# A change to a kernel

A Trainium2 kernel in raw Bass. Each change is traced through the code before it is run; then its result is given, and at the end why.

## The inputs

From the reference program:

~~~python
kernel_name = 'mk_gps_d1_gnn_r8_f167b3'
~~~

The reference program's inputs, by name, type and shape:

~~~text
x: float32 [1250, 768]
src: int32 [41250]
dst: int32 [41250]
L0_gnn_t: float32 []
L0_gnn_W1: float32 [768, 1536]
L0_gnn_b1: float32 [1536]
L0_gnn_bn_gamma: float32 [1536]
L0_gnn_bn_beta: float32 [1536]
L0_gnn_bn_mean: float32 [1536]
L0_gnn_bn_var: float32 [1536]
L0_gnn_W2: float32 [1536, 768]
L0_gnn_b2: float32 [768]
L0_mix_Wq: float32 [768, 768]
L0_mix_Wk: float32 [768, 768]
L0_mix_Wv: float32 [768, 768]
L0_mix_Wo: float32 [768, 768]
L0_mix_proj: float32 [256, 64]
L0_ffn_router_w: float32 [768, 8]
L0_ffn_router_b: float32 [8]
L0_ffn_w1: float32 [8, 768, 256]
L0_ffn_w2: float32 [8, 768, 256]
L0_ffn_w3: float32 [8, 256, 768]
~~~

## The kernel

This version passes the check below. Parts that the changes do not touch are left out, as marked.

~~~python
import concourse.bass as bass
from concourse import mybir
from contextlib import ExitStack
F32, F32R = mybir.dt.float32, mybir.dt.float32r
BF16, FP16, I32 = mybir.dt.bfloat16, mybir.dt.float16, mybir.dt.int32
ALU = mybir.AluOpType
ACT = mybir.ActivationFunctionType
X_AXIS = mybir.AxisListType.X
class Chain:
    def __init__(self, eng, sem):
        self.eng, self.sem, self.start, self.n = eng, sem, 0, 0
    def at(self, start):
        self.start, self.n = start, 0
    def __call__(self, ins):
        self.n += 1
        ins.then_inc(self.sem, 1)
        self.eng.wait_ge(self.sem, self.start + self.n)
def build(nc, x, src, dst, t, W1, b1, gamma, beta, mean, var, W2, b2, Wq, Wk, Wv, Wo, proj,
          router_w, router_b, w1, w2, w3, out):
    N, D = x.shape
    P = 125
    BLK = N // P
    PAIRS = BLK // 2
    K = D // 128
    M, DH = proj.shape
# ... lines 26 to 30 left out
    BANKS = [(0, 512), (512, 1024), (1024, N)]
    E = src.shape[0]
    ET = 324
    GT = 4
    EG = ET // GT
# ... lines 36 to 38 left out
    HALF = D // 2
    NE, _, FH = w1.shape
    FC = FH // 128
    SB = 17
    SLOTS = SB * 128
# ... lines 44 to 47 left out
    with ctx:
        def sem(name):
            return ctx.enter_context(nc.semaphore(name))
        def sems(name, n):
            return [sem(f"{name}{i}") for i in range(n)]
        ARENA = 212800
        arena = ctx.enter_context(nc.sbuf_tensor("arena", [128, ARENA], mybir.dt.uint8))
        base_off = nc.sbuf_base - ARENA
        def at(name, shape, dt, off):
            size = 2 if dt in (BF16, FP16) else 4
            for n in shape[1:]:
                size *= n
            assert off % 32 == 0 and off + size <= ARENA, (name, off, size)
            return nc.alloc_sbuf_tensor_at(name, shape, dt, offset=base_off + off)
# ... lines 62 to 72 left out
        O_X = 15360
        O_T = O_X + 60032
        O_V = O_T + 30720
        O_C = O_V + 33024
        O_W = O_C + 60064
        const = Region(0, O_X)
        ident = const("ident", [128, 128], F32)
        ones = const("ones", [128, 128], F32)
# ... lines 81 to 88 left out
        kmax = const("kmax", [128, BLK, 2], F32)
# ... lines 90 to 92 left out
        vsum = const("vsum", [128, 2, DH + 1], F32)
# ... lines 94 to 96 left out
        qmx = const("qmx", [128, 2, 2], F32)
        qbias = const("qbias", [128, 2, 2], F32)
# ... lines 99 to 105 stand in the diff
        gidx = const("gidx", [16, EG, GT], F32)
        blo = const("blo", [16, 1], F32)
# ... lines 108 to 111 left out
        limi = const("limi", [1, 32], I32)
# ... lines 113 to 121 left out
        logit = const("logit", [128, BLK, NE], F32)
        prob = const("prob", [128, BLK], F32)
# ... lines 124 to 133 left out
        idxy = const("idxy", [128, BLK], I32)
        tok = const("tok", [128, SB], I32)
# ... lines 136 to 155 left out
        V = r_v("V", [128, BLK, 2, DH + 1], F32)
        r_c = Region(O_C, O_W)
        KTh = r_c("KTh", [128, N], F32R)
        KTl = r_c("KTl", [128, N], F32R)
        QTh = r_c("QTh", [128, N], F32R)
        QTl = r_c("QTl", [128, N], F32R)
        VT = r_c("VT", [128, N], F32)
        sq = r_c("sq", [128, N], F32)
        kp = r_c("kp", [128, 2, BLK, M], F32)
        att = r_c("att", [128, BLK, 128], F32)
        r_w = Region(O_W, ARENA)
        qe = r_w("qe", [128, 2, 2, M], F32)
        qpT = r_w("qpT", [128, 2, 2, 2, P], F32)
        ctxs = r_w("ctxs", [128, 2, 2, DH + 1], F32)
        projh = r_w("projh", [128, 2 * M], F32R)
        projl = r_w("projl", [128, 2 * M], F32R)
        CT = at("CT", [128, BLK, N], F32R, O_C)
# ... lines 173 to 179 stand in the diff
        woraw = r_v("woraw", [128, K, HALF], F32)
        atth = at("atth", [128, 2, K, P], F32R, O_C + 50016)
        attl = at("attl", [128, 2, K, P], F32R, O_W)
        rtile = at("rtile", [128, 2, HALF], F32, O_W + 8192)
        r_t = Region(O_T, O_C)
# ... lines 185 to 188 left out
        r_w = Region(O_W, ARENA)
# ... lines 190 to 201 left out
        x1 = at("x1", [128, BLK, D], F32, O_T + 12288)
# ... lines 203 to 220 left out
        r_f = Region(O_T + 49152, ARENA)
# ... lines 222 to 224 left out
        w12l[1] = r_f("w12l1", [128, K, 2 * FH], F32R)
        w3h[1] = r_f("w3h1", [128, FC, D], F32R)
        w3l[1] = r_f("w3l1", [128, FC, D], F32R)
        xg = r_f("xg", [128, 2, D], F32)
        xgh = r_f("xgh", [128, 2, K, 128], F32R)
        xgl = r_f("xgl", [128, 2, K, 128], F32R)
        gate = r_f("gate", [128, FH], F32)
        hid = r_f("hid", [128, FH], F32)
# ... lines 233 to 242 stand in the diff
        res_d = nc.dram_tensor("res_scratch", (N, D), F32).ap()
        def blocks(ap):
            return ap.rearrange("(b p) d -> p b d", p=P)
        x_b, xn_b, res_b = blocks(x), blocks(xn_d), blocks(res_d)
        tok_d = nc.dram_tensor("token_of_slot", (SLOTS, 1), I32).ap()
        xn2_d = nc.dram_tensor("xn2_scratch", (N, D), F32).ap()
        y_d = nc.dram_tensor("expert_out_scratch", (SLOTS, D), BF16).ap()
        def cols_by_k(w):
            return w.rearrange("(k p) n -> p k n", p=128)
        s_x = sems("s_x", PAIRS)
# ... lines 253 to 256 left out
        s_prd = sem("s_prd")
# ... lines 258 to 265 left out
        s_xst = sems("s_xst", 2)
        s_rst = sems("s_rst", 2)
# ... lines 268 to 276 left out
        s_kl = sem("s_kl")
# ... lines 278 to 280 left out
        s_qh = sem("s_qh")
        s_ql = sem("s_ql")
        s_kd = sem("s_kd")
# ... lines 284 to 290 left out
        s_ke = sem("s_ke")
# ... lines 292 to 295 left out
        s_cx = sem("s_cx")
        s_cxs = sem("s_cxs")
        s_qdg = sem("s_qdg")
        s_qd = sem("s_qd")
# ... lines 300 to 308 left out
        s_pad = sem("s_pad")
# ... lines 310 to 315 stand in the diff
        s_ct = sem("s_ct")
# ... lines 317 to 323 left out
        s_rl = sems("s_rl", 2)
        s_ro = sem("s_ro")
        s_rs = sems("s_rs", 2)
        s_ml = sems("s_ml", 2)
# ... lines 328 to 338 left out
        s_w1r = sems("s_w1r", 2)
# ... lines 340 to 343 left out
        s_w2r = sems("s_w2r", 2)
# ... lines 345 to 349 left out
        s_r2l = sems("s_r2l", 2)
        s_r2 = sem("s_r2")
        s_r2s = sems("s_r2s", 2)
# ... lines 353 to 356 left out
        s_xn2s = sems("s_xn2s", 2)
        s_x2t = sem("s_x2t")
# ... lines 359 to 371 stand in the diff
        s_fl = sem("s_fl")
        s_f3h = sem("s_f3h")
        s_f3 = sem("s_f3")
        s_g = sems("s_g", 2)
# ... lines 376 to 383 left out
        s_hl = sem("s_hl")
# ... lines 385 to 394 stand in the diff
            for i in range(PAIRS):
# ... lines 396 to 408 left out
            with sp.Fori(0, HP) as j:
                sp.wait_ge(s_wsp, j + 1)
                for n, w in enumerate((Wk, Wv, Wq)):
                    sp.dma_start(wraw[:, n], cols_by_k(w)[:, :, bass.ds(j * 128, 128)]).then_inc(s_wl, 16)
            sp.wait_ge(s_cst, 16)
            sp.dma_start(tok_d.rearrange("(p b) o -> p (b o)", b=SB), zeros[:, 0:2 * SB].bitcast(I32)).then_inc(s_rw, 16)
            sp.dma_start(rw[:], router_w.rearrange("(k p) e -> p k e", p=128)).then_inc(s_rw, 16)
            sp.dma_start(rb[:], router_b.rearrange("(a e) -> a e", a=1)).then_inc(s_rw, 16)
            for i in range(2):
                sp.wait_ge(s_rst[i], 32 * PAIRS)
# ... lines 419 to 428 left out
            for n in range(2 * BLK):
                h, b = n // BLK, n % BLK
                if n == 1:
                    sp.wait_ge(s_wol, 1)
                    sp.dma_start(woraw[:], cols_by_k(Wo)[:, :, HALF:D]).then_inc(s_wor, 16)
                residual(n + 1, rtile, s_rl, s_rs)
                sp.wait_ge(s_ro, n + 1)
                sp.dma_start(res_b[:, b, HALF * h:HALF * h + HALF], rtile[0:P, n % 2]).then_inc(s_rs[n % 2], 16)
            for i in range(2):
                sp.wait_ge(s_xst[i], 32 * PAIRS)
# ... lines 439 to 453 left out
            for i in range(2):
                sp.wait_ge(s_rs[i], 16 * BLK)
# ... lines 456 to 461 left out
            for n in range(2 * BLK):
# ... lines 463 to 467 left out
                elif n + 1 < 2 * BLK:
                    sp.wait_ge(s_r2, n)
                    sp.dma_start(rtile2[0:P, (n + 1) % 2], res_b[:, b + 1, HALF:D]).then_inc(s_r2l[(n + 1) % 2], 16)
# ... lines 471 to 475 left out
                if n == BLK:
# ... lines 477 to 479 left out
                    sp.dma_start(x1[0:P, :, 0:HALF], res_b[:, :, 0:HALF]).then_inc(s_x1l, 16)
# ... lines 481 to 483 left out
            def load_expert(n, u, again=True):
# ... lines 485 to 487 left out
                sp.dma_start(w12raw[u][:, :, 0:FH], w1[bass.ds(e, 1)].rearrange("a (k p) h -> p (a k) h", p=128)).then_inc(s_fr[u], 16)
                sp.dma_start(w12raw[u][:, :, FH:2 * FH], w2[bass.ds(e, 1)].rearrange("a (k p) h -> p (a k) h", p=128)).then_inc(s_fr[u], 16)
                if again:
                    sp.wait_ge(s_f3, n - 1)
                sp.dma_start(w3raw[u][:], w3[bass.ds(e, 1)].rearrange("a (k p) h -> p (a k) h", p=128)).then_inc(s_f3r[u], 16)
# ... lines 493 to 498 left out
            for b in range(BLK):
                sp.wait_ge(s_fin, b + 1)
                sp.dma_start(blocks(out)[0:112, b], x1[0:112, b]).then_inc(s_out, 16)
                sp.dma_start(blocks(out)[112:P, b], x1[112:P, b]).then_inc(s_out, 16)
            sp.wait_ge(s_out, 32 * BLK)
        @block.gpsimd
        def _(pool):
            chain = Chain(pool, c_pool)
            nc.gpsimd.memset(ident[:], 0.0).then_inc(c_pool, 1)
            nc.gpsimd.memset(ones[:], 1.0).then_inc(c_pool, 1)
            nc.gpsimd.iota(iota[:], [[1, N]], base=0, channel_multiplier=0, allow_small_or_imprecise_dtypes=True).then_inc(s_cst, 1)
            nc.gpsimd.iota(gidx[:], [[1, EG], [0, GT]], base=0, channel_multiplier=0, allow_small_or_imprecise_dtypes=True).then_inc(s_cst, 1)
            nc.gpsimd.iota(blo[:], [[0, 1]], base=0, channel_multiplier=P, allow_small_or_imprecise_dtypes=True).then_inc(s_cst, 1)
            nc.gpsimd.memset(zeros[:], 0.0).then_inc(s_cst, 1)
            nc.gpsimd.iota(k128[:], [[128, SB]], base=0, channel_multiplier=0, allow_small_or_imprecise_dtypes=True).then_inc(s_cst, 1)
            nc.gpsimd.iota(upto[:], [[1, SB]], base=0, channel_multiplier=0, allow_small_or_imprecise_dtypes=True).then_inc(s_cst, 1)
            nc.gpsimd.iota(down[:], [[-1, NE]], base=NE, channel_multiplier=0, allow_small_or_imprecise_dtypes=True).then_inc(s_cst, 1)
            nc.gpsimd.iota(tokid[:], [[P, BLK]], base=0, channel_multiplier=1).then_inc(s_cst, 1)
            nc.gpsimd.memset(eps5[:], 1e-5).then_inc(s_cst, 1)
            nc.gpsimd.memset(vsum[:, :, DH:DH + 1], RATIO * EPS * BLK).then_inc(s_cst, 1)
# ... lines 519 to 554 left out
            pool.wait_ge(s_route, SLOTS_D)
            for b in range(BLK):
# ... lines 557 to 566 stand in the diff
                        pool.wait_ge(s_gt, n - 1)
                    nc.gpsimd.indirect_dma_start(out=xg[:, n % 2, :], out_offset=None, in_=xn2_d,
                                                 in_offset=bass.IndirectOffsetOnAxis(ap=tok[:, n:n + 1], axis=0)).then_inc(s_g[n % 2], 16)
            gather(0)
            for n in range(SB):
                u = n % 2
                gather(n + 1)
                pool.wait_ge(s_f3h, n + 1)
                nc.gpsimd.tensor_tensor(w3l[u][:], w3raw[u][:], w3h[u][:].bitcast(F32), ALU.subtract).then_inc(s_f3, 1)
# ... lines 576 to 585 stand in the diff
            for dup in range(2):
                act.dma_start(praw[:, :, 64 * dup:64 * dup + 64], proj.rearrange("(c p) d -> p c d", p=128)).then_inc(s_par, 16)
# ... lines 588 to 591 left out
            def deviation(h):
                act.wait_ge(s_var, PAIRS * (h + 1))
                nc.scalar.activation(stdev[0:P, PAIRS * h:PAIRS * (h + 1)], meanvar[0:P, PAIRS * h:PAIRS * (h + 1), 1],
                                     ACT.Sqrt, bias=eps5[0:P, :]).then_inc(s_sd, 1)
# ... lines 596 to 604 left out
            for b in range(BLK):
                if b == PAIRS:
                    deviation(1)
                    act.wait_ge(s_pre, BN_ROWS)
                    nc.scalar.activation(bns[:, 0, :], bank(7)[:, 3 * HC:4 * HC], ACT.Sqrt, bias=eps5[:]).then_inc(s_bnv, 1)
# ... lines 610 to 621 left out
            for i in range(2):
                act.wait_ge(s_xst[i], 32 * PAIRS)
                act.wait_ge(s_rst[i], 32 * PAIRS)
            def norm2(b):
                act.wait_ge(s_v2, b + 1)
                nc.scalar.activation(sd2[0:P, b:b + 1], mv2[0:P, b, 1:2], ACT.Sqrt, bias=eps5[0:P, :]).then_inc(s_sd2, 1)
# ... lines 628 to 635 left out
            with act.Fori(0, HP) as j:
                act.wait_ge(s_vps, 3 * j + 3)
                nc.scalar.activation(VT[:], PA[:, 0:N], ACT.Copy).then_inc(s_vt, 1)
                for n, (c0, c1) in enumerate(BANKS):
                    act.wait_ge(s_kps, 3 * j + n + 1)
                    nc.scalar.activation(KTh[:, c0:c1], PB[:, c0:c1], ACT.Copy)
                    nc.scalar.activation(sq[:, c0:c1], PB[:, c0:c1], ACT.Square).then_inc(s_kh, 1)
# ... lines 643 to 649 stand in the diff
                for n, (c0, c1) in enumerate(BANKS):
                    act.wait_ge(s_qps, 3 * j + n + 1)
                    nc.scalar.activation(QTh[:, c0:c1], PB[:, c0:c1], ACT.Copy)
                    nc.scalar.activation(sq[:, c0:c1], PB[:, c0:c1], ACT.Square).then_inc(s_qh, 1)
                    if n == 1:
                        act.wait_ge(s_stc, j + 1)
                        for a in range(2):
                            ins = nc.scalar.activation(kfac[0:P, :, a], kexp[0:P, :, a], ACT.Exp, bias=nstab[0:P, a:a + 1])
                        ins.then_inc(s_kf, 1)
                def put_attT(b):
                    act.wait_ge(s_aT, BLK * j + b + 1)
                    nc.scalar.activation(attT[:, bass.ds(j, 1), P * b:P * b + P],
                                         bank(4 + b % 2)[:, 0:P].rearrange("p (a n) -> p a n", a=1),
                                         ACT.Copy).then_inc(s_as, 1)
                for u in range(BLK):
                    act.wait_ge(s_qb, BLK * j + u + 1)
                    if u >= 2:
                        act.wait_ge(s_qt, BLK * j + u - 1)
                    for a in range(2):
# ... lines 669 to 675 stand in the diff
                    if u >= 6:
# ... lines 677 to 682 stand in the diff
                    act.wait_ge(s_ct, 3 * b + i + 1)
                    nc.scalar.activation(CT[0:P, 4 * i:4 * i + n, P * b:P * b + P],
# ... lines 685 to 695 left out
            def exponentials(c):
                if c >= K:
                    return
                u = c % 2
                act.wait_ge(s_ms, c + 1)
                if c >= 1:
                    act.wait_ge(s_ep, c)
                nc.scalar.activation(Ef[0:P], msg[0:P, u], ACT.Exp, bias=mbias[0:P, :], scale=tb[0:P, :]).then_inc(s_ex, 1)
                if c >= 2:
                    act.wait_ge(s_sum, 2 * (c - 1))
                act.wait_ge(s_ex, c + 1)
                nc.scalar.activation(parts[u][0][0:P], Ef[0:P], ACT.Copy).then_inc(s_eh, 1)
                act.wait_ge(s_mm, c + 1)
# ... lines 709 to 723 stand in the diff
                    exponentials(c + 1)
                act.wait_ge(s_ag, c + 1)
# ... lines 726 to 738 left out
            for m in range(HC):
                w1_parts(m + 1)
                act.wait_ge(s_z, m + 1)
                nc.scalar.activation(HT[:, m, :], PS[:, 1536 * (m % 2):1536 * (m % 2) + N], ACT.Relu,
                                     bias=bns[:, 2, m:m + 1], scale=bns[:, 1, m:m + 1]).then_inc(s_h, 1)
# ... lines 744 to 768 left out
            nc.scalar.activation(sume[0:P], sume[0:P], ACT.Exp).then_inc(s_se, 1)
# ... lines 770 to 790 left out
            def expert_out(n, u, i):
# ... lines 792 to 797 left out
                act.dma_start(y_d.rearrange("(b p) d -> p b d", p=128)[:, bass.ds(n, 1), :], yb[:, u:u + 1, :]).then_inc(s_ys[u], 16)
# ... lines 799 to 825 left out
        def _(dve):
# ... lines 827 to 831 left out
            def edges_to_float():
                dve.wait_ge(s_e, 96)
# ... lines 834 to 841 stand in the diff
                dve.wait_ge(s_pre, EDGE_ROWS)
                chain(nc.vector.tensor_scalar(emask[0:BLK, 0], bank(5)[0:BLK, 0:ET], blo[0:BLK], None, ALU.is_ge))
                chain(nc.vector.tensor_scalar(emask[0:BLK, 1], bank(4)[0:BLK, 0:ET], blo[0:BLK], float(P), ALU.subtract, ALU.is_lt))
                chain(nc.vector.tensor_tensor(emask[0:BLK, 0], emask[0:BLK, 0], emask[0:BLK, 1], ALU.mult))
                g = gidx[0:BLK].rearrange("p g t -> p (g t)")
                chain(nc.vector.scalar_tensor_tensor(out=emask[0:BLK, 1], in0=g, scalar=1.0, in1=emask[0:BLK, 0],
                                                     op0=ALU.add, op1=ALU.mult))
# ... lines 849 to 856 left out
                nc.vector.tensor_tensor(elim[0:BLK, 2:3], elim[0:BLK, 1:2], elim[0:BLK, 0:1], ALU.subtract).then_inc(s_prd, 1)
            def edge_limits():
# ... lines 859 to 861 left out
                nc.vector.tensor_copy(limi[0:1, 0:30], limf[0:1, 0:30]).then_inc(s_prd, 1)
            def batch_norm():
# ... lines 864 to 869 left out
                nc.vector.tensor_tensor(bns[:, 2, :], bnc[:, 4, :], bnc[:, 1, :], ALU.add).then_inc(s_prd, 1)
            def normalise(b):
# ... lines 872 to 875 left out
                nc.vector.tensor_scalar(xn[0:P, b % 2], xin[0:P, b], meanvar[0:P, b, 0:1], rstd[0:P, b:b + 1],
                                        ALU.subtract, ALU.mult).then_inc(s_xn, 1)
# ... lines 878 to 902 left out
            for a in range(2):
                chain(nc.vector.tensor_scalar(pscaled[64 * a:64 * a + 64, M * a:M * a + M], bank(6)[64 * a:64 * a + 64, 0:M],
                                              NORM, None, ALU.mult))
            chain(nc.vector.tensor_copy(projh[:], pscaled[:]))
            nc.vector.tensor_tensor(projl[:], pscaled[:], projh[:].bitcast(F32), ALU.subtract).then_inc(s_prd, 1)
            dve.wait_ge(s_prd, PROJ_D)
# ... lines 909 to 915 stand in the diff
                chain(nc.vector.tensor_scalar(logit[0:P], logit[0:P], 0.0, None, ALU.is_equal))
                chain(nc.vector.tensor_tensor(logit[0:P], logit[0:P], down[0:P].unsqueeze(1).to_broadcast(grid), ALU.mult))
                chain(nc.vector.reduce_max(best[0:P], logit[0:P], X_AXIS))
                nc.vector.tensor_tensor(onehot[0:P], logit[0:P], best[0:P].unsqueeze(2).to_broadcast(grid), ALU.is_equal).then_inc(s_route, 1)
                dve.wait_ge(s_se, 1)
                chain(nc.vector.reduce_sum(prob[0:P], sume[0:P], X_AXIS))
                chain(nc.vector.reciprocal(prob[0:P], prob[0:P]))
# ... lines 923 to 950 left out
            def stabiliser():
# ... lines 952 to 957 left out
                nc.vector.tensor_scalar(mrow[0:1, 4:5], mrow[0:1, 3:4], -1.0, SHIFT, ALU.mult, ALU.add).then_inc(s_prd, 1)
            first = chain.n
            PER = 6 + 3 * BLK
            with dve.Fori(0, HP) as j:
                chain.at(j * PER + first)
                def low_bank(low, high, ready, done, n):
                    c0, c1 = BANKS[n]
                    dve.wait_ge(ready, 3 * j + n + 1)
                    nc.vector.tensor_tensor(low[:, c0:c1], PB[:, c0:c1], high[:, c0:c1].bitcast(F32), ALU.subtract).then_inc(done, 1)
                for n in range(3):
# ... lines 968 to 974 stand in the diff
                dve.wait_ge(s_kdg, j + 1)
                nc.vector.tensor_copy(kdiag[0:P], bank(5)[0:P, 256:276].rearrange("p (b a) -> p b a", a=2)).then_inc(s_kdc, 1)
                dve.wait_ge(s_kdc, j + 1)
                chain(nc.vector.tensor_tensor(kexp[0:P], kmax[0:P], kdiag[0:P], ALU.subtract))
                dve.wait_ge(s_vtp, j + 1)
                chain(nc.vector.reduce_sum(vsum[0:P, :, 0:DH], PA[0:P, 0:1280].rearrange("p (b a d) -> p a d b", b=BLK, a=2), X_AXIS))
                chain(nc.vector.tensor_scalar(vsum[0:P, :, 0:DH], vsum[0:P, :, 0:DH], RATIO * EPS, None, ALU.mult))
# ... lines 982 to 984 left out
                nc.vector.tensor_scalar(dg[0:2, :], ident[0:2, 0:2], gmx[0:2, :], None, ALU.mult).then_inc(s_dg, 1)
                low_bank(QTl, QTh, s_qh, s_ql, 1)
                dve.wait_ge(s_stb, j + 1)
                nc.vector.tensor_scalar(nstab[0:P, :], bank(7)[0:P, 0:2], -1.0, None, ALU.mult).then_inc(s_stc, 1)
# ... lines 989 to 994 left out
                nc.vector.tensor_scalar(V[0:P, :, :, DH], kfac[0:P], RATIO, None, ALU.mult).then_inc(s_v, 1)
                low_bank(QTl, QTh, s_qh, s_ql, 2)
                dve.wait_ge(s_qdg, j + 1)
                chain(nc.vector.tensor_copy(qdiag[0:P], bank(5)[0:P, 256:276].rearrange("p (b a) -> p b a", a=2)))
                def bias(u):
                    dve.wait_ge(s_qd, BLK * j + u + 1)
# ... lines 1001 to 1004 left out
                def features(u):
# ... lines 1006 to 1008 left out
                    nc.vector.tensor_scalar(qpT[:, u % 2], bank(1 + u % 2)[:, 0:4 * P].rearrange("p (a c n) -> p a c n", a=2, c=2),
                                            EPS, RATIO, ALU.add, ALU.mult).then_inc(s_qp, 1)
                def normal(u):
# ... lines 1012 to 1014 left out
                    nc.vector.tensor_tensor(att[0:P, u, :].rearrange("p (a d) -> p a d", a=2), o[:, :, 0:DH],
                                            rden[0:P, u % 2].unsqueeze(2).to_broadcast([P, 2, DH]), ALU.mult).then_inc(s_at, 1)
                for u in range(BLK + 4):
                    if u < BLK:
                        bias(u)
                    if 2 <= u < BLK + 2:
                        features(u - 2)
                    if u >= 4:
# ... lines 1023 to 1028 stand in the diff
                    dve.wait_ge(s_pre, STAB)
                    nc.vector.tensor_copy(mbias[:], bank(7)[:, 0:1]).then_inc(s_prd, 1)
# ... lines 1031 to 1043 left out
            def exponentials(c):
                if c >= K:
                    return
                u = c % 2
                if c == 0:
                    dve.wait_ge(s_ow, 2 * BLK)
                dve.wait_ge(s_ml[u], 16 * (c // 2 + 1))
# ... lines 1051 to 1069 stand in the diff
                if c >= 1:
                    exponentials(c + 1)
# ... lines 1072 to 1101 left out
            def second_layer(n):
# ... lines 1103 to 1105 left out
                where = rtile2[0:P, n % 2] if h == 0 else x1[0:P, b, HALF:D]
                nc.vector.tensor_tensor(where, rtile2[0:P, n % 2], bank(n % 2)[0:P, 0:HALF], ALU.add).then_inc(s_r2, 1)
# ... lines 1108 to 1114 left out
            def apply_norm2(b):
# ... lines 1116 to 1120 left out
                nc.vector.tensor_scalar(xn2[0:P, b % 2], x1[0:P, b], mv2[0:P, b, 0:1], sd2[0:P, b:b + 1],
                                        ALU.subtract, ALU.mult).then_inc(s_xn2, 1)
# ... lines 1123 to 1128 left out
            for n in range(6, 2 * BLK + 2):
# ... lines 1130 to 1132 left out
                    norm2(n - BLK - 2)
                if n >= BLK + 3:
# ... lines 1135 to 1141 stand in the diff
                nc.vector.tensor_tensor(w12l[u][:], w12raw[u][:], w12h[u][:].bitcast(F32), ALU.subtract).then_inc(s_fl, 1)
            def rows_parts(n, u):
# ... lines 1144 to 1148 left out
            def expert_gate(n):
                dve.wait_ge(s_sg, n + 1)
                nc.vector.tensor_tensor(hid[:], gate[:], bank(2)[:, FH:2 * FH], ALU.mult).then_inc(s_hd, 1)
# ... lines 1152 to 1164 left out
            with dve.Fori(0, SB // 2) as i:
                for u in range(2):
# ... lines 1167 to 1174 stand in the diff
            pe.wait_ge(s_cst, 16)
            for b in range(BLK):
# ... lines 1177 to 1184 left out
                if b == 1:
                    pe.wait_ge(s_prd, EDGE_F)
# ... lines 1187 to 1192 left out
                if b == 3:
                    pe.wait_ge(s_prd, EDGE_MM)
# ... lines 1195 to 1199 left out
                if b == 6:
                    pe.wait_ge(s_prd, EDGE_EL)
                    pe.wait_ge(s_prd, BN_D)
# ... lines 1203 to 1212 left out
            pe.wait_ge(s_prd, PROJ_D)
            def project(j, n, where, done, i):
                c0, c1 = BANKS[i]
                for k in range(K):
                    for w, xt in ((wh, XTh), (wh, XTl), (wl, XTh)):
                        ins = nc.tensor.matmul(where[:, c0:c1], w[:, n, k, :], xt[:, k, c0:c1],
# ... lines 1219 to 1240 stand in the diff
                    for a in range(2):
                        for c in range(2):
# ... lines 1243 to 1245 left out
                def attend(u):
                    pe.wait_ge(s_qp, BLK * j + u + 1)
                    if u >= 2:
                        pe.wait_ge(s_at, BLK * j + u - 1)
                    if u == 0:
                        pe.wait_ge(s_cxs, j + 1)
                    for a in range(2):
                        for c in range(2):
                            ins = nc.tensor.matmul(bank(3 * (u % 2))[0:P, 65 * a:65 * a + 65], qpT[:, u % 2, a, c, :], ctxs[:, a, c, :], start=(c == 0), stop=(c == 1))
                    ins.then_inc(s_o, 1)
                def turn_att(b):
                    pe.wait_ge(s_at, BLK * j + b + 1)
                    if b == 1:
                        pe.wait_ge(s_qb, BLK * j + 1)
# ... lines 1260 to 1272 stand in the diff
                for i in range(3):
                    project(j, 0, PB, s_kps, i)
                pe.wait_ge(s_vt, j + 1)
                for b in range(BLK):
# ... lines 1277 to 1288 stand in the diff
                nc.tensor.transpose(bank(6)[0:2, 0:P], km[0:P, :], ident[0:P, 0:P]).then_inc(s_kmT, 1)
                project(j, 2, PB, s_qps, 1)
                pe.wait_ge(s_dg, j + 1)
                nc.tensor.matmul(bank(7)[0:P, 0:2], ones[0:2, 0:P], dg[0:2, :], start=True, stop=True).then_inc(s_stb, 1)
                pe.wait_ge(s_kdc, j + 1)
# ... lines 1294 to 1307 stand in the diff
                    project(j + 1, 1, PA, s_vps, 1)
# ... lines 1309 to 1317 left out
                project(0, 1, PA, s_vps, i)
# ... lines 1319 to 1324 stand in the diff
                if n == 2:
                    pe.wait_ge(s_prd, MROW_D)
                    nc.tensor.matmul(bank(7)[:, 0:1], ones[0:1, :], mrow[0:1, 4:5], start=True, stop=True).then_inc(s_pre, 1)
# ... lines 1328 to 1332 left out
                for k in range(K):
                    for q, w in ((atth, woh), (atth, wol), (attl, woh)):
                        ins = nc.tensor.matmul(bank(n % 2)[0:P, 0:HALF], q[:, n % 2, k, :], w[:, k, :],
# ... lines 1336 to 1342 stand in the diff
            def turn_counts(b):
                pe.wait_ge(s_cr, b + 1)
# ... lines 1345 to 1351 left out
            for b in range(BLK):
                if b >= 2:
                    pe.wait_ge(s_cr, b - 1)
                counts = PS[0:P, 1536 * (b % 2):1536 * (b % 2) + 1536]
                for c in range(3):
                    nc.tensor.matmul(counts[:, 512 * c:512 * c + 512], zeros[:, 0:P], zeros[:], start=True, stop=False, skip_group_check=True)
# ... lines 1358 to 1366 stand in the diff
                    ins = nc.tensor.matmul(counts[:, 512 * c:512 * c + 2], zeros[:, 0:P], zeros[:, 0:2], start=False, stop=True,
# ... lines 1368 to 1418 left out
            def router(b):
                pe.wait_ge(s_x2s, b + 1)
                where = bank(4)[0:P, NE * b:NE * b + NE]
                for k in range(K):
                    nc.tensor.matmul(where, xn2T[:, b % 2, k, :], rw[:, k, :], start=(k == 0), stop=False)
                nc.tensor.matmul(where, ones[0:1, 0:P], rb[:], start=False, stop=True).then_inc(s_lg, 1)
# ... lines 1425 to 1439 left out
            nc.tensor.matmul(bank(6)[0:P, 0:BLK * NE], ones[0:P, 0:P], hot, start=True, stop=True).then_inc(s_rk, 1)
            def turn_rows(n, u, i):
                pe.wait_ge(s_g[u], i * 16 + 16)
# ... lines 1443 to 1512 left out
~~~

## The check

Each version is built for the chip and then run in the instruction-level simulator with its race detector on. The run must end, and the outputs must be finite and agree with the reference within bounds. A version can fail by a data race, a semaphore race, a deadlock, NaN or inf, wrong values, a read of memory that it has not written, or a refusal by the build. The simulator fills memory that was never written with NaN and refuses most reads of bytes that still belong to an earlier tile.

## Change 1, to the kernel above

~~~diff
--- before.py
+++ after.py
@@ -99,7 +99,7 @@
         rden = const("rden", [128, 2, 2], F32)
         qdiag = const("qdiag", [128, BLK, 2], F32)
         tri = const("tri", [128, 128], F32)
-        dcol = const("dcol", [128, ET], F32)
+        dneg = const("dneg", [128, ET], F32)
         scol = const("scol", [128, ET], F32)
         iota = const("iota", [128, N], FP16)
         zeros = const("zeros", [128, 512], BF16)
@@ -173,7 +173,8 @@
         crow = at("crow", [128, 2, N], F32, O_C + 50016)
         r_w = Region(O_W, ARENA)
         ohs = r_w("ohs", [128, GT, N], BF16)
-        ohd = r_w("ohd", [128, GT, 128], BF16)
+        ohd = r_w("ohd", [128, GT, P], BF16)
+        dist = r_w("dist", [128, GT, P], BF16)
         r_v = Region(O_V, O_V + 3 * 9216)
         woh = r_v("woh", [128, K, HALF], F32R)
         wol = r_v("wol", [128, K, HALF], F32R)
@@ -233,10 +234,11 @@
         hidh = r_f("hidh", [128, FC, 128], F32R)
         hidl = r_f("hidl", [128, FC, 128], F32R)
         yb = r_f("yb", [128, 2, D], BF16)
-        yg = r_f("yg", [128, 2, D], BF16)
+        yg = at("yg", [128, BLK, D], BF16, O_T + 49152)
         PS = ctx.enter_context(nc.psum_tensor("PS", [128, 4096], F32))
         PA = PS[:, 0:1536]
         PB = PS[:, 1536:3072]
+        KBANK = (6, 7, 3, 4)
         def bank(i):
             return PS[:, 512 * i:512 * (i + 1)]
         xn_d = nc.dram_tensor("xn_scratch", (N, D), F32).ap()
@@ -310,6 +312,8 @@
         s_e = sem("s_e")
         s_bnv = sem("s_bnv")
         s_oh = sems("s_oh", 2)
+        s_od = sems("s_od", 2)
+        s_ab = sem("s_ab")
         s_ohf = sems("s_ohf", 2)
         s_cn = sem("s_cn")
         s_cr = sem("s_cr")
@@ -359,13 +363,11 @@
         s_x2s = sem("s_x2s")
         s_rw = sem("s_rw")
         s_lg = sem("s_lg")
-        s_lgs = sem("s_lgs")
         s_se = sem("s_se")
         s_route = sem("s_route")
         SHIFTED, ONE_HOT, EXPERTS, SLOTS_D = range(1, 5)
         s_rk = sem("s_rk")
         s_ts = sem("s_ts")
-        s_tl = sem("s_tl")
         s_fr = sems("s_fr", 2)
         s_f3r = sems("s_f3r", 2)
         s_fh = sem("s_fh")
@@ -385,10 +387,11 @@
         s_y = sem("s_y")
         s_yb = sem("s_yb")
         s_ys = sems("s_ys", 2)
-        s_yg = sems("s_yg", 2)
         s_fin = sem("s_fin")
         def turn_limits(eng):
             return [0] + [eng.value_load(limi[0:1, BLK + b:BLK + b + 1], min_val=b + 1, max_val=(b + 1) * EG) for b in range(BLK)]
+        def turn_offsets(eng):
+            return [eng.value_load(limi[0:1, 2 * BLK + b:2 * BLK + b + 1], min_val=-b * EG, max_val=EG) for b in range(BLK)]
         block = ctx.enter_context(nc.Block())
         @block.sync
         def _(sp):
@@ -557,10 +560,10 @@
                 nc.gpsimd.indirect_dma_start(out=tok_d, out_offset=bass.IndirectOffsetOnAxis(ap=idxt[0:P, b:b + 1], axis=0),
                                              in_=tokid[0:P, b:b + 1], in_offset=None).then_inc(s_ts, 16)
             pool.wait_ge(s_ts, 16 * BLK)
-            pool.dma_start(tok[:], tok_d.rearrange("(p b) o -> p (b o)", b=SB)).then_inc(s_tl, 16)
+            pool.dma_start(tok[:], tok_d.rearrange("(p b) o -> p (b o)", b=SB)).then_inc(s_ts, 16)
             for i in range(2):
                 pool.wait_ge(s_xn2s[i], 16 * PAIRS)
-            pool.wait_ge(s_tl, 16)
+            pool.wait_ge(s_ts, 16 * BLK + 16)
             def gather(n):
                 if n < SB:
                     if n >= 2:
@@ -576,10 +579,8 @@
             for i in range(2):
                 pool.wait_ge(s_ys[i], 16 * (SB // 2 + 2 - i))
             for b in range(BLK):
-                if b >= 2:
-                    pool.wait_ge(s_fin, b - 1)
-                nc.gpsimd.indirect_dma_start(out=yg[0:P, b % 2, :], out_offset=None, in_=y_d,
-                                             in_offset=bass.IndirectOffsetOnAxis(ap=idxy[0:P, b:b + 1], axis=0)).then_inc(s_yg[b % 2], 16)
+                nc.gpsimd.indirect_dma_start(out=yg[0:P, b, :], out_offset=None, in_=y_d,
+                                             in_offset=bass.IndirectOffsetOnAxis(ap=idxy[0:P, b:b + 1], axis=0)).then_inc(s_g[b // PAIRS], 16)
         @block.scalar
         def _(act):
             act.dma_start(b2row[0:P, :], b2.rearrange("(a n) -> a n", a=1).to_broadcast([P, D])).then_inc(s_par, 16)
@@ -643,7 +644,7 @@
                 for b in range(BLK):
                     act.wait_ge(s_kb, BLK * j + b + 1)
                     for a in range(2):
-                        ins = nc.scalar.activation(kp[0:P, a, b, :], bank(6 + b % 2)[0:P, M * a:M * a + M], ACT.Exp,
+                        ins = nc.scalar.activation(kp[0:P, a, b, :], bank(KBANK[b % 4])[0:P, M * a:M * a + M], ACT.Exp,
                                                    bias=kneg[0:P, b, a:a + 1])
                     ins.then_inc(s_ke, 1)
                 act.wait_ge(s_kdg, j + 1)
@@ -669,7 +670,7 @@
                         ins = nc.scalar.activation(qe[0:P, u % 2, a, :], bank(6 + u % 2)[0:P, M * a:M * a + M],
                                                    ACT.Exp, bias=qbias[0:P, u % 2, a:a + 1])
                     ins.then_inc(s_qe, 1)
-                    if u == 1:
+                    if u == 3:
                         act.wait_ge(s_cx, j + 1)
                         nc.scalar.activation(ctxs[:], bank(3)[:, 0:260].rearrange("p (a c d) -> p a c d", a=2, c=2),
                                              ACT.Copy).then_inc(s_cxs, 1)
@@ -677,6 +678,8 @@
                         put_attT(u - 6)
                 for b in range(BLK - 6, BLK):
                     put_attT(b)
+            turns = turn_limits(nc.scalar)
+            offsets = turn_offsets(nc.scalar)
             def put_counts(b):
                 for i in range(3):
                     n = min(4, BLK - 4 * i)
@@ -709,15 +712,29 @@
                 nc.scalar.activation(parts[u][2][0:P], msg[0:P, u], ACT.Copy).then_inc(s_mh, 1)
             act.wait_ge(s_prd, STAB_D)
             act.wait_ge(s_ow, 2 * BLK)
-            exponentials(0)
-            exponentials(1)
-            for b in range(BLK):
+            for i in range(2):
+                act.wait_ge(s_rs[i], 16 * BLK)
+            def store_counts(b):
                 act.wait_ge(s_cn, b + 1)
                 if b >= 2:
                     act.wait_ge(s_ct, 3 * (b - 1))
                 nc.scalar.activation(crow[0:P, b % 2, :], PS[0:P, 1536 * (b % 2):1536 * (b % 2) + N], ACT.Copy).then_inc(s_cr, 1)
+            for b in range(BLK):
+                if b in (3, 4):
+                    exponentials(b - 3)
+                with act.Fori(turns[b], turns[b + 1]) as n:
+                    g = nc.s_assert_within(n + offsets[b], 0, EG - 1, skip_runtime_bounds_check_because="turns map to groups first .. end - 1 of the block, all within the list")
+                    for h in range(2):
+                        u0, u1 = GT // 2 * h, GT // 2 * (h + 1)
+                        act.wait_ge(s_ohf[h], n + 1)
+                        for u in range(u0, u1):
+                            ins = nc.scalar.activation(dist[:, u, :], iota[:, P * b:P * b + P], ACT.Abs, bias=dneg[:, bass.ds(g * GT + u, 1)])
+                        ins.then_inc(s_ab, 1)
+                        act.wait_ge(s_ab, n * 2 + h + 1)
+                        nc.scalar.activation(ohd[:, u0:u1, :], dist[:, u0:u1, :], ACT.Relu, bias=ones[:, 0:1], scale=-1.0).then_inc(s_od[h], 1)
                 if b >= 1:
                     put_counts(b - 1)
+                store_counts(b)
             put_counts(BLK - 1)
             for c in range(K):
                 if c >= 1:
@@ -834,8 +851,8 @@
                 nc.vector.tensor_copy(edf[0:ER], edi[0:ER]).then_inc(s_prd, 1)
             def edge_columns():
                 dve.wait_ge(s_pre, EDGE_COLS)
-                for i in range(2):
-                    nc.vector.tensor_copy((dcol, scol)[i][:], bank(4 + i)[:, 0:ET]).then_inc(s_prd, 1)
+                nc.vector.tensor_scalar(dneg[:], bank(4)[:, 0:ET], -1.0, None, ALU.mult).then_inc(s_prd, 1)
+                nc.vector.tensor_copy(scol[:], bank(5)[:, 0:ET]).then_inc(s_prd, 1)
                 nc.vector.tensor_reduce(tmm[0:ER, 0, :], edf[0:ER, 0], X_AXIS, ALU.min).then_inc(s_prd, 1)
                 nc.vector.tensor_reduce(tmm[0:ER, 1, :], edf[0:ER, 0], X_AXIS, ALU.max).then_inc(s_prd, 1)
             def edge_ranges():
@@ -909,7 +926,6 @@
             nc.vector.reduce_max(gmax[:], XTh[:].bitcast(F32).rearrange("p k n -> p (k n)"), X_AXIS).then_inc(s_prd, 1)
             def route():
                 grid = [P, BLK, NE]
-                dve.wait_ge(s_lgs, 1)
                 chain(nc.vector.reduce_max(best[0:P], logit[0:P], X_AXIS))
                 chain(nc.vector.tensor_tensor(logit[0:P], logit[0:P], best[0:P].unsqueeze(2).to_broadcast(grid), ALU.subtract))
                 nc.vector.tensor_copy(sume[0:P], logit[0:P]).then_inc(s_route, 1)
@@ -968,7 +984,7 @@
                     low_bank(KTl, KTh, s_kh, s_kl, n)
                 for u in range(BLK):
                     dve.wait_ge(s_kd, BLK * j + u + 1)
-                    chain(nc.vector.reduce_max(kmax[0:P, u], bank(6 + u % 2)[0:P, :].rearrange("p (a m) -> p a m", a=2), X_AXIS))
+                    chain(nc.vector.reduce_max(kmax[0:P, u], bank(KBANK[u % 4])[0:P, :].rearrange("p (a m) -> p a m", a=2), X_AXIS))
                     nc.vector.tensor_scalar(kneg[0:P, u], kmax[0:P, u], -1.0, None, ALU.mult).then_inc(s_kb, 1)
                 chain(nc.vector.reduce_max(km[0:P], kmax[0:P].rearrange("p b a -> p a b"), X_AXIS))
                 nc.vector.sem_inc(s_ksum, 1)
@@ -1023,6 +1039,8 @@
                         normal(u - 4)
                 assert chain.n == PER, (chain.n, PER)
             chain.at(first + HP * PER)
+            turns = turn_limits(nc.vector)
+            offsets = turn_offsets(nc.vector)
             stabiliser()
             for n in range(2 * BLK + 2):
                 if n == 4:
@@ -1051,19 +1069,16 @@
                 nc.vector.tensor_scalar(msg[0:P, u], msg[0:P, u], 0.0, 1e-7, ALU.max, ALU.add).then_inc(s_ms, 1)
                 dve.wait_ge(s_ex, c + 1)
                 nc.vector.tensor_tensor(msg[0:P, u], Ef[0:P], msg[0:P, u], ALU.mult).then_inc(s_mm, 1)
-            exponentials(0)
-            exponentials(1)
             for i in range(2):
                 dve.wait_ge(s_rs[i], 16 * BLK)
-            turns = turn_limits(nc.vector)
-            offsets = [nc.vector.value_load(limi[0:1, 2 * BLK + b:2 * BLK + b + 1], min_val=-b * EG, max_val=EG) for b in range(BLK)]
             for b in range(BLK):
+                if b in (3, 4):
+                    exponentials(b - 3)
                 with dve.Fori(turns[b], turns[b + 1]) as n:
                     g = nc.s_assert_within(n + offsets[b], 0, EG - 1, skip_runtime_bounds_check_because="turns map to groups first .. end - 1 of the block, all within the list")
                     for h in range(2):
                         dve.wait_ge(s_ohf[h], n + 1)
                         for u in range(GT // 2 * h, GT // 2 * (h + 1)):
-                            nc.vector.tensor_scalar(ohd[:, u, 0:P], iota[:, P * b:P * b + P], dcol[:, bass.ds(g * GT + u, 1)], None, ALU.is_equal)
                             ins = nc.vector.tensor_scalar(ohs[:, u, :], iota[:], scol[:, bass.ds(g * GT + u, 1)], None, ALU.is_equal)
                         ins.then_inc(s_oh[h], 1)
             for c in range(K):
@@ -1135,7 +1150,7 @@
                     apply_norm2(n - BLK - 3)
             apply_norm2(BLK - 1)
             dve.wait_ge(s_lg, BLK)
-            nc.vector.tensor_copy(logit[0:P], bank(4)[0:P, 0:NE * BLK].rearrange("p (b e) -> p b e", b=BLK)).then_inc(s_lgs, 1)
+            chain(nc.vector.tensor_copy(logit[0:P], bank(4)[0:P, 0:NE * BLK].rearrange("p (b e) -> p b e", b=BLK)))
             route()
             def expert_parts(n, u):
                 dve.wait_ge(s_fh, n + 1)
@@ -1167,8 +1182,8 @@
                     expert_turn(i * 2 + u, u, i)
             expert_turn(SB - 1, 0, SB // 2, last=True)
             for b in range(BLK):
-                dve.wait_ge(s_yg[b % 2], 16 * (b // 2 + 1))
-                nc.vector.scalar_tensor_tensor(out=x1[0:P, b], in0=yg[0:P, b % 2], scalar=prob[0:P, b:b + 1], in1=x1[0:P, b],
+                dve.wait_ge(s_g[b // PAIRS], 16 * (len(range(b // PAIRS, SB, 2)) + PAIRS))
+                nc.vector.scalar_tensor_tensor(out=x1[0:P, b], in0=yg[0:P, b], scalar=prob[0:P, b:b + 1], in1=x1[0:P, b],
                                                op0=ALU.mult, op1=ALU.add).then_inc(s_fin, 1)
         @block.tensor
         def _(pe):
@@ -1219,22 +1234,21 @@
                                                start=(k == 0 and w is wh and xt is XTh), stop=(k == K - 1 and w is wl))
                 ins.then_inc(done, 1)
             def head_pair(j, last):
-                def dash(u, th, tl):
+                def dash(u, th, tl, where):
                     for q, w in ((th, projh), (th, projl), (tl, projh)):
-                        ins = nc.tensor.matmul(bank(6 + u % 2)[0:P, :], q[:, P * u:P * u + P], w[:],
+                        ins = nc.tensor.matmul(bank(where)[0:P, :], q[:, P * u:P * u + P], w[:],
                                                start=(q is th and w is projh), stop=(q is tl))
                     return ins
                 def diag():
                     for b in range(BLK):
                         ins = nc.tensor.matmul(bank(5)[0:P, 256 + 2 * b:258 + 2 * b], sq[:, P * b:P * b + P], ind[:], start=True, stop=True)
                     return ins
-                def context(a):
-                    for c in range(2):
-                        g = 2 * a + c
-                        for b in range(BLK):
-                            nc.tensor.matmul(bank(3)[:, 65 * g:65 * g + 65], kp[0:P, a, b, 128 * c:128 * c + 128], V[0:P, b, a, :],
-                                             start=(b == 0), stop=False)
-                        ins = nc.tensor.matmul(bank(3)[:, 65 * g:65 * g + 65], ones[0:P, :], vsum[0:P, a, :], start=False, stop=True)
+                def context(a, c):
+                    g = 2 * a + c
+                    for b in range(BLK):
+                        nc.tensor.matmul(bank(3)[:, 65 * g:65 * g + 65], kp[0:P, a, b, 128 * c:128 * c + 128], V[0:P, b, a, :],
+                                         start=(b == 0), stop=False)
+                    ins = nc.tensor.matmul(bank(3)[:, 65 * g:65 * g + 65], ones[0:P, :], vsum[0:P, a, :], start=False, stop=True)
                     return ins
                 def turn(u):
                     pe.wait_ge(s_qe, BLK * j + u + 1)
@@ -1260,13 +1274,13 @@
                     if b >= 2:
                         pe.wait_ge(s_as, BLK * j + b - 1)
                     nc.tensor.transpose(bank(4 + b % 2)[:, 0:P], att[0:P, b, :], ident[0:P, 0:P]).then_inc(s_aT, 1)
-                def step(u):
+                def step(u, attends=True):
                     if u < BLK:
                         pe.wait_ge(s_qe, BLK * j + u - 1)
-                        dash(u, QTh, QTl).then_inc(s_qd, 1)
+                        dash(u, QTh, QTl, 6 + u % 2).then_inc(s_qd, 1)
                     if u - 2 < BLK:
                         turn(u - 2)
-                    if 0 <= u - 3 < BLK:
+                    if attends and 0 <= u - 3 < BLK:
                         attend(u - 3)
                     if u >= 5:
                         turn_att(u - 5)
@@ -1277,12 +1291,13 @@
                     ins = nc.tensor.transpose(PA[0:P, 128 * b:128 * b + 128], VT[:, P * b:P * b + P], ident[:])
                 ins.then_inc(s_vtp, 1)
                 for u in range(BLK):
-                    if u % 4 == 0:
-                        pe.wait_ge(s_kl, 3 * j + u // 4 + 1)
-                    if u >= 2:
-                        pe.wait_ge(s_ke, BLK * j + u - 1)
-                    dash(u, KTh, KTl).then_inc(s_kd, 1)
+                    if u in (0, 3, 8):
+                        pe.wait_ge(s_kl, 3 * j + (u + 5) // 4)
+                    if u >= 4:
+                        pe.wait_ge(s_ke, BLK * j + u - 3)
+                    dash(u, KTh, KTl, KBANK[u % 4]).then_inc(s_kd, 1)
                 diag().then_inc(s_kdg, 1)
+                pe.wait_ge(s_ke, BLK * j + BLK - 2)
                 project(j, 2, PB, s_qps, 0)
                 pe.wait_ge(s_ksum, j + 1)
                 pe.wait_ge(s_ke, BLK * j + BLK)
@@ -1294,14 +1309,20 @@
                 project(j, 2, PB, s_qps, 2)
                 pe.wait_ge(s_stc, j + 1)
                 pe.wait_ge(s_ql, 3 * j + 1)
-                dash(0, QTh, QTl).then_inc(s_qd, 1)
-                dash(1, QTh, QTl).then_inc(s_qd, 1)
+                dash(0, QTh, QTl, 6).then_inc(s_qd, 1)
+                dash(1, QTh, QTl, 7).then_inc(s_qd, 1)
                 pe.wait_ge(s_v, j + 1)
-                context(0)
+                pe.wait_ge(s_qh, 3 * j + 3)
+                diag().then_inc(s_qdg, 1)
+                context(0, 0)
+                context(0, 1)
                 pe.wait_ge(s_ql, 3 * j + 3)
-                diag().then_inc(s_qdg, 1)
-                context(1).then_inc(s_cx, 1)
-                for u in range(2, BLK + 3):
+                step(2)
+                context(1, 0)
+                step(3, attends=False)
+                context(1, 1).then_inc(s_cx, 1)
+                attend(0)
+                for u in range(4, BLK + 3):
                     step(u)
                 if not last:
                     pe.wait_ge(s_wok, j + 2)
@@ -1319,6 +1340,7 @@
             with pe.Fori(0, HP - 1) as j:
                 head_pair(j, last=False)
             head_pair(HP - 1, last=True)
+            turns = turn_limits(nc.tensor)
             pe.wait_ge(s_prd, GMAX_D)
             nc.tensor.transpose(bank(7)[0:1, 0:128], gmax[:], ident[:]).then_inc(s_pre, 1)
             for n in range(2 * BLK):
@@ -1336,7 +1358,6 @@
                                                start=(k == 0 and q is atth and w is woh), stop=(k == K - 1 and q is attl))
                 ins.then_inc(s_ow, 1)
             pe.wait_ge(s_ro, 2 * BLK)
-            turns = turn_limits(nc.tensor)
             pe.wait_ge(s_prd, STAB_D)
             for u in range(2):
                 pe.sem_inc(s_ohf[u], 1)
@@ -1358,9 +1379,10 @@
                 with pe.Fori(turns[b], turns[b + 1]) as n:
                     for h in range(2):
                         pe.wait_ge(s_oh[h], n + 1)
+                        pe.wait_ge(s_od[h], n + 1)
                         for u in range(GT // 2 * h, GT // 2 * (h + 1)):
                             for c0, c1 in BANKS:
-                                ins = nc.tensor.matmul(counts[:, c0:c1], ohd[:, u, 0:P], ohs[:, u, c0:c1], start=False, stop=False,
+                                ins = nc.tensor.matmul(counts[:, c0:c1], ohd[:, u, :], ohs[:, u, c0:c1], start=False, stop=False,
                                                        skip_group_check=True)
                         ins.then_inc(s_ohf[h], 1)
                 for c in range(3):
~~~

### Trace

1. Hunks in order.
- `dcol` becomes `dneg`, same size.
- `ohd` narrows to P; `dist` is new in the O_W region.
- `yg` grows to BLK blocks and moves to O_T+49152. `KBANK = (6, 7, 3, 4)` is added.
- Semaphores: `s_od`, `s_ab` added; `s_lgs`, `s_tl`, `s_yg` removed. `turn_offsets` added.
- Pool: the `tok` load counts on `s_ts`; the final gathers count on `s_g`.
- ACT: K exponentials read `KBANK`; the `ctxs` copy moves from u == 1 to u == 3; ACT builds `ohd` by Abs and Relu; exponentials 0 and 1 move to b = 3, 4; `store_counts` follows `put_counts(b - 1)`.
- DVE: `dneg`, `KBANK`, no `ohd`, chained logit copy, new final waits.
- PE: dash banks, `s_kl`/`s_ke` waits, context split in four, Q `diag()` moved earlier, `s_od` wait, `turn_limits` earlier.

2. Sizes. O_W = 15360 + 60032 + 30720 + 33024 + 60064 = 199200, so the region holds 13600 bytes. `ohs` takes 4·1250·2 = 10000, `ohd` and `dist` 1000 each: 12000 before rounding to 32. It fits. `woh` fills 9216 = K·HALF·4, hence K = 6, D = 768, HALF = 384. `x1` ends at O_T+12288+30720 = O_T+43008, below `yg`, which runs to O_T+64512. `yg` lies over expert buffers, but Pool first waits on both `s_ys` totals, so all expert outputs have been stored. That closes it.

3. K dashes in banks 3 and 4. PB is banks 3, 4, 5, and the K projection sits there. Is bank 3 drained when dash(2) writes it? At u = 0 the wait is `s_kl` >= 3j + 5//4 = 3j+1. DVE's `low_bank` 0 waited on `s_kh`, which follows both ACT reads of that bank, so bank 3 is free. u = 3 waits 3j+2, freeing bank 4 before dash(3). u = 4 reads columns 500..624, covered by 3j+2. u = 8 reads 1000..1124 and waits 13//4 = 3. All counts agree.

4. Reuse of the K banks. u = 4 writes bank 6 and waits `s_ke` >= 10j+1, so exp(0) is done, and its max preceded it through `s_kb`. u = 9 writes bank 7 and waits 10j+6, so exp(5) is done. Before Q project 0 into bank 3 (last used by u = 6) the wait is 10j+8, covering u <= 7. Project 1 into bank 4 follows the full 10j+10. The K `diag()` writes bank 5 columns 256..275 after the u = 8 wait for `s_kl` 3j+3, so DVE's read of bank 5 has ended. Clean.

5. Q diag in its new place. PE now runs `pe.wait_ge(s_v, j + 1)`, `pe.wait_ge(s_qh, 3 * j + 3)`, `diag().then_inc(s_qdg, 1)`; only after context(0, 0) and context(0, 1) comes `pe.wait_ge(s_ql, 3 * j + 3)`. Is `sq` complete? ACT's third Square increments `s_qh` to 3j+3, so the data operand is ready. The destination is `bank(5)[0:P, 256 + 2 * b:258 + 2 * b]`. Who else is in bank 5 then?

6. DVE executes `nc.vector.tensor_scalar(V[0:P, :, :, DH], ...).then_inc(s_v, 1)`, then `low_bank(QTl, QTh, s_qh, s_ql, 2)`. For n = 2, c0 = 1024 and c1 = 1250, so PB[:, 1024:1250] is columns 0..225 of bank 5. It waits for `s_qh` >= 3j+3, the same value PE waits for. With j = 0: `s_v` reaches 1, `s_qh` reaches 3, then DVE's subtract reads bank 5 on all partitions while PE's ten diag matmuls write bank 5 on partitions 0..124. Neither waits for the other: DVE's `s_ql` increment to 3 is awaited only after diag, and DVE's wait on `s_qdg` stands after `low_bank`. Before the change, `s_ql` 3j+3 preceded diag.

7. Do disjoint columns save it? The Trainium skill's PSUM page says a TensorE write and a VectorE access in one bank and quadrant at the same time raise a collision even at disjoint columns, and that guarding must go by bank. The kernel's own `if b == 1: pe.wait_ge(s_qb, BLK * j + 1)` in `turn_att` keeps columns 0..124 of bank 5 apart from the `qdiag` read at 256..275, likewise a guard by bank. The overlap therefore stands as an unordered pair in one bank. It is also likely in time, as both sides are released by the same two events.

8. The split context and its waits. ACT at u = 3 needs dash(3) and turn(1), both issued in step(3) ahead of context(1, 1), so `s_cx` is reachable. attend(0) then waits for `s_cxs` and `s_qp`; DVE features(0) runs at its u = 2. bias(4) needs dash(4), issued after attend(0), and attend(0) does not need bias(4). No cycle. Bank 3 receives the four groups one after another with no other bank 3 write among them; attend(1) comes after the `ctxs` copy. The rest of `turn` is left out.

9. ACT one-hot. FP16 `iota` is exact to 1249; Abs(iota − d) is 0 at the match and at least 1 elsewhere, also after BF16 rounding. Relu(1 − dist) gives 1 or 0. `s_ab` after trip n, half h is 2n+h+1, as waited. Overwriting `dist` and `ohd` waits on `s_ohf[h]` n+1, which follows PE's matmuls on the previous trip and thus its `s_od` wait. `dneg` is written by `edge_columns` under the same `s_prd` steps as before.

10. Moved exponentials and counts. Both engines run exponentials(0) and (1) at b = 3 and 4, ahead of their Fori, so they match each other. `put_counts(b - 1)` needs turns of crow b−1, stored in the previous trip; PE's calls of `turn_counts` are in left-out lines. The unseen placement cannot be judged.

11. Tail counts. b < 5: `s_g[0]` is 16·(9+5) = 224; b >= 5: 16·(8+5) = 208. Both are full totals, so completion order within a set does not matter. `s_ts` 160 then 176 is ordered by Pool's own wait. The chained logit copy is followed by a DVE wait.

12. Weighing. The arithmetic, space and counts close. The forecast rests on the Q `diag()` of the first head pair: PE writes bank 5 while DVE's `low_bank` 2 may still read it, with nothing ordering them. It is met early, before any result is stored. The remaining doubt is whether the detector looks at whole banks for disjoint columns. A race report on bank 5 is expected.

Verdict before the run: it fails with a data race (chance of passing: 10 in 100).

### Result

The version failed with a data race.

~~~text
PsumBankConflict: PSUM bank conflict (core 0): PE WRITE(PS) and the earlier DVE READ(PS) both use PSUM bank 5, partitions 0-31, and nothing orders them: the earlier instruction is DVE instruction #138 and engine PE is only synchronized with DVE instructions through #137.
Prior Instruction I-2803 : DVE TensorTensor wait:S[s_qh]>=R[DVE_tmp_2675] out=[dt.float32r@QTl_127_set+1024:[[1250, 128], [1, 226]]] in=[dt.float32@PS_set+2560:[[4096, 128], [1, 226]], dt.float32@QTh_126_set+1024:[[1250, 128], [1, 226]]] op=AluOpType.subtract  update:S[s_ql]++1
Current Instruction I-4587 :  PE Matmult wait:S[s_qh]>=R[PE_tmp_4487] out=[dt.float32@PS_set+2816:[[4096, 125], [1, 2]]] in=[dt.float32@ind_52_set:[[2, 128], [1, 2]], dt.float32@sq_129_set:[[1250, 128], [1, 125]]] start_tensor_calc=True stop_tensor_calc=True tile_size=(128, 128) tile_position=(0, 0) 
~~~

## Trying a fix

Step 6 already found this fault. DVE instruction #138, I-2803, is `low_bank(QTl, QTh, s_qh, s_ql, 2)`, reading PS from column 2560. The PE Matmult I-4587, writing at 2816, is Q `diag()`. Both wait only for `s_qh`, both use bank 5. PE must wait for the full `s_ql` count first.

~~~diff
--- before.py
+++ after.py
@@ -1313,9 +1313,8 @@
                 dash(1, QTh, QTl, 7).then_inc(s_qd, 1)
                 pe.wait_ge(s_v, j + 1)
-                pe.wait_ge(s_qh, 3 * j + 3)
+                pe.wait_ge(s_ql, 3 * j + 3)
                 diag().then_inc(s_qdg, 1)
                 context(0, 0)
                 context(0, 1)
-                pe.wait_ge(s_ql, 3 * j + 3)
                 step(2)
                 context(1, 0)
~~~

DVE raises `s_ql` to 3j+3 after its bank 5 read, and it waited for `s_qh` 3j+3 first, so the wait orders both the bank and `sq`. DVE reaches that increment straight after `s_v`, without needing `diag()` or a context, so no cycle arises. Later steps still have `QTl` covered. The remaining risk is a fault hidden behind this one: the moved exponentials, the count turns in left-out lines, or the `yg` overlay. Chance of passing: 77 in 100.

The patched version passed the check.

The run confirms that the wait on `s_ql` orders the bank 5 accesses and builds no cycle; it was not run on a chip. The patch cures the fault. It gives up the chance that `context(0, 0)` and `context(0, 1)` overlap `low_bank` 2, which neither needs to wait for. In the cause, "Both wait only for `s_qh`" is too strong: PE had also passed `pe.wait_ge(s_v, j + 1)`. The left-out lines were not tested alone.

## Why change 1 failed

The deciding rule, in the message and the Trainium skill's PSUM page, is that two engines must be ordered by bank and quadrant, not by address. Before the change, `pe.wait_ge(s_ql, 3 * j + 3)` stood ahead of the Q `diag()` and supplied that order. That page reports error 1004 and mostly wrong reader data on trn2, so a chip would be at risk of both whenever the two accesses overlap in time.

The trace in hindsight. The forecast was right, and by the true cause. Steps 5 to 7 decided it and hold. The result settles the doubt left in step 12: the checker reports two engines in one bank and the same group of 32 partitions, at disjoint columns too. Steps 8 and 10 touched left-out lines (the rest of `turn`, the calls of `turn_counts`) and said so. The patched version keeps the split contexts, the `KBANK` use and the ACT one-hot, so their closures in steps 3, 4, 8 and 9 agree with a simulator pass.

To carry over. When a matmul is moved ahead of a semaphore wait, check every other engine's access to the PSUM bank and quadrants it writes that the wait used to order, even at disjoint columns; a wait that shows the matmul's input is ready need not order every reader of its output bank: here `s_qh` orders ACT's reads of bank 5, but not DVE's.
